# A change to a kernel

A Trainium2 kernel in raw Bass. Each change is traced through the code before it is run; then its result is given, and at the end why.

## The inputs

From the reference program:

~~~python
kernel_name = 'mk_xattn_ffn_d1_seqx_r2_6e580a'
~~~

The reference program's inputs, by name, type and shape:

~~~text
x: float32 [4, 2048, 512]
ctx_1024: float32 [4, 154, 512]
L0_xattn_Wq: float32 [512, 512]
L0_xattn_bq: float32 [512]
L0_xattn_Wk: float32 [512, 512]
L0_xattn_bk: float32 [512]
L0_xattn_Wv: float32 [512, 512]
L0_xattn_bv: float32 [512]
L0_xattn_Wo: float32 [512, 512]
L0_xattn_bo: float32 [512]
L0_ffn_w1: float32 [2048, 512]
L0_ffn_conv_w: float32 [2048, 1, 3]
L0_ffn_conv_b: float32 [2048]
L0_ffn_w2: float32 [512, 2048]
~~~

## The kernel

This version passes the check below. Parts that the changes do not touch are left out, as marked.

~~~python
from contextlib import ExitStack
import concourse.bass as bass
from concourse import mybir
ALU = mybir.AluOpType
ACT = mybir.ActivationFunctionType
AX = mybir.AxisListType
F32 = mybir.dt.float32
F16 = mybir.dt.float16
F8 = mybir.dt.float8e4
P = 128
HALF = 1536.0
ROUND = 1.5 * 2.0 ** 23
# ... lines 13 to 17 left out
def build(nc, x, ctx_in, Wq, bq, Wk, bk, Wv, bv, Wo, bo, w1, conv_w, conv_b, w2, out):
    NBATCH, L, D = x.shape
    S = ctx_in.shape[1]
    CH = w1.shape[0]
    HD = 32
    NG = D // P
    J = P // HD
    H = NG * J
    KT = D // P
    CT = CH // P
    TB = 512
    TT = TB // P
    BPB = L // TB
    NB = NBATCH * BPB
# ... lines 32 to 35 left out
    PAIR = 2 * S
    CG = CT // 4
    NS = NG * (J + 1)
    assert D == 512 and S0 < S <= SA and BPB == 4 and CG == 4 and TT == 4
    xf = x.rearrange("b l d -> (b l) d")
    of = out.rearrange("b l d -> (b l) d")
    kh_d = nc.dram_tensor("kh_scratch", (P, NG, SK), F16).ap()
    kl_d = nc.dram_tensor("kl_scratch", (P, NG, SK), F16).ap()
    v_d = nc.dram_tensor("v_scratch", (SK, D), F32).ap()
    fx_d = nc.dram_tensor("fx_scratch", (3 * NB + 1, D), F32).ap()
    def at(t, per, k):
        return t * per + k
    with ExitStack() as ctx:
        def sb(name, shape, dt):
            return ctx.enter_context(nc.sbuf_tensor(name, shape, dt))
        def sem(name):
            return ctx.enter_context(nc.semaphore(name))
        identf = sb("identf", [P, P], F32)
        identh = sb("identh", [P, P], F16)
        onesf = sb("onesf", [P, P], F32)
        maskq = sb("maskq", [P, 2, S], F16)
        maskk = sb("maskk", [P, S], F16)
        maskt = sb("maskt", [P, S], F16)
        negh = sb("negh", [P, P], F16)
        onesh = sb("onesh", [P, TB], F16)
        mhalf = sb("mhalf", [P, TT], F32)
        WqT = sb("WqT", [P, 2, KT, D], F16)
        WoT = sb("WoT", [P, 2, KT, D], F16)
        w1T = sb("w1T", [P, KT, CH], F8)
        w2T = sb("w2T", [P, CT, D], F8)
# ... lines 66 to 68 left out
        csum2 = sb("csum2", [P, D], F16)
# ... lines 70 to 72 left out
        kB = sb("kB", [P, NG, J * S], F16)
        kst = sb("kst", [3 * HD + 1, H, SA], F16)
        va = sb("va", [P, H, HV], F32)
        vt = sb("vt", [P, NG, J * HV], F32)
        xr = sb("xr", [P, 5, TT, D], F32)
        xn = sb("xn", [P, TT, D], F32)
        hl = sb("hl", [P, 2, KT, TB], F16)
        qhl = hl
        qs = sb("qs", [P, H, TB], F16)
        pexp = sb("pexp", [P, 3, TB], F32)
        osb = sb("osb", [P, NG, TB], F32)
        xqT = sb("xqT", [P, KT, TB], F16)
        srow = sb("srow", [P, TB], F32)
        h = sb("h", [P, CT // 2, TB, 2], F32)
        GW = TB + 2
# ... lines 88 to 92 left out
        pm = sb("pm", [P, TB], F32)
        hqb = sb("hqb", [P, CT, TB], F16)
        r2 = sb("r2", [P, TB], F32)
# ... lines 96 to 109 left out
        negm = sb("negm", [P, TT, H], F16)
        negmT = sb("negmT", [H, TB], F16)
        ps = ctx.enter_context(nc.psum_tensor("ps", [P, 8, 512], F32))
        A = [ps[:, i, :] for i in range(6)]
        F = [ps[:, 6 + i, :] for i in range(2)]
        TURN = [A[0], A[1], A[4], A[5]]
        OT = [A[5], A[4], F[0], F[1]]
        OB = [A[4], A[5], F[0], F[1]]
        YB = [A[4], A[5], F[1], A[5]]
# ... lines 119 to 125 left out
        fxr = osb[0:N3, 0, :]
        fx2 = osb[0:NF, 1, :]
        fxq = osb[0:N3, 2, :].bitcast(F16)[:, 0:D]
        fxT = osb[:, 3, :].bitcast(F16)[:, 0:KT * N3].rearrange("p (k t) -> p k t", k=KT)
        fg = xnf[:, 0:CT * N3].rearrange("p (c t) -> p c t", c=CT)
        fh = xnf[:, 640:640 + CT * NF].rearrange("p (c t) -> p c t", c=CT)
        fhq = xnf[:, 896:1024].bitcast(F16)[:, 0:CT * NF].rearrange("p (c t) -> p c t", c=CT)
        fsr = xnf[:, 1024:1024 + N3]
        fpm = xnf[:, 1088:1088 + NF]
        fst = xnf[0:N3, 1152:1158]
        fmv = xnf[0:N3, 1160:1162]
        fnw = xnf[0:N3, 1164:1168]
        fq = xnf[0:N3, 1168:1172]
        fm2 = xnf[0:NF, 1176:1181]
        def ring(t):
            return xr[:, (t + 4) % 5]
        def ybank(s, i):
            if s == NB - 1:
                return A[i]
            if s == NB:
                return (A[4], A[5], A[2], A[3])[i]
            if s == NB + 1:
                return (A[4], A[5], A[3], F[1])[i]
            return YB[i]
        def spread_bo(s):
            return pm if s == -1 else srow
        def centred(i):
# ... lines 153 to 161 stand in the diff
            return h[:, c // 2, :, c % 2]
# ... lines 163 to 169 stand in the diff
            return xn[:].rearrange("p i d -> p (i d)").bitcast(F16)[:, k * TB:(k + 1) * TB]
        stage = h[:].rearrange("p a t e -> p (a t e)")
        wnat = stage[:, 0:4 * KT * D].rearrange("p (w i k) -> p w i k", w=4, i=KT)
        w1nat = stage.rearrange("p (c k) -> p c k", k=D)
        w2nat = stage.rearrange("p (i c) -> p i c", c=CH)
        w1tern = hqb[:]
        w2tern = hqb[:].rearrange("p c t -> p (c t)").rearrange("p (i c) -> p i c", c=CH)
        qsv = qs[:].rearrange("p h t -> p (h t)")
        WkT = qsv[:, 0:2 * KT * D].rearrange("p (a k n) -> p a k n", a=2, k=KT)
        WvT = w2T[:].rearrange("p c d -> p (c d)").bitcast(F16).rearrange("p (a k n) -> p a k n", a=2, k=KT)
        xrv = xr[:].rearrange("p a i d -> p (a i d)")
        ctxm = xrv[:, 0:NBATCH * D].rearrange("p (b d) -> p b d", b=NBATCH)
        ctxt = xrv[0:S1, NBATCH * D:2 * NBATCH * D].rearrange("p (b d) -> p b d", b=NBATCH)
        ctxT = xrv[:, 4096:4096 + KT * SK].bitcast(F16).rearrange("p (a k s) -> p a k s", a=2, k=KT)
        kvrow = srow[0:2].bitcast(F16)[:, 0:2 * D].rearrange("p (a t) -> p a t", a=2)
        dg = qsv.bitcast(F32)[:, 0:3 * 7 * P].rearrange("p (n k j) -> p n k j", n=7, k=3)
        khl = hqb[:, CT // 2:CT, :].rearrange("p c t -> p (c t)")
        vsb = osb[:]
        V_AT = (0, 1, 2, 3, 0)
        const_ok = sem("const_ok")
        ctx_ld = sem("ctx_ld")
        w_ld = [sem(f"w_ld{w}") for w in range(4)]
        small_in = sem("small_in")
        brow_in = sem("brow_in")
        bo_in = sem("bo_in")
        ba_ok = sem("ba_ok")
# ... lines 196 to 224 left out
        xth = sem("xth")
        xtl = sem("xtl")
        q_ok = sem("q_ok")
        qh_ok = sem("qh_ok")
        ql_ok = sem("ql_ok")
        q_in = sem("q_in")
        sq_ok = sem("sq_ok")
        mx_ok = sem("mx_ok")
        mt_ok = sem("mt_ok")
        mtc = sem("mtc")
        m_in = sem("m_in")
        s_ok = sem("s_ok")
        e_ok = sem("e_ok")
        pv_ok = sem("pv_ok")
        rz_ok = sem("rz_ok")
        at_ok = sem("at_ok")
        ot_ok = sem("ot_ok")
        ah_ok = sem("ah_ok")
        al_ok = sem("al_ok")
        op_ok = sem("op_ok")
        x2_ok = sem("x2_ok")
        sv_ok = sem("sv_ok")
        zx_ok = sem("zx_ok")
        za_ok = sem("za_ok")
        ln2 = sem("ln2")
# ... lines 250 to 257 stand in the diff
        fx_in = sem("fx_in")
        fx_dve = sem("fx_dve")
        fx_pw = sem("fx_pw")
        fx_act = sem("fx_act")
        fx_pe = sem("fx_pe")
        h1_ok = sem("h1_ok")
        g_ok = sem("g_ok")
        nb_ok = sem("nb_ok")
        dg_ok = sem("dg_ok")
        cv_ok = sem("cv_ok")
        c0_ok = sem("c0_ok")
        c1_ok = sem("c1_ok")
        c2_ok = sem("c2_ok")
        c2m_ok = sem("c2m_ok")
        c2p_ok = sem("c2p_ok")
        si_ok = sem("si_ok")
        pm_ok = sem("pm_ok")
        pmt_ok = sem("pmt_ok")
        fm = sem("fm")
        r2_ok = sem("r2_ok")
        r2c = sem("r2c")
        u_ok = sem("u_ok")
        v_ok = sem("v_ok")
        hq_ok = sem("hq_ok")
        y_ok = sem("y_ok")
        of_ok = sem("of_ok")
# ... lines 284 to 337 left out
        def _(sp):
            for i, b in enumerate((bk, bv)):
                sp.dma_start(osb[0:1, i, :], b.rearrange("(a d) -> a d", a=1)).then_inc(brow_in, 16)
# ... lines 341 to 350 left out
            def load_x(t):
                sp.dma_start(ring(t), xf[bass.ds(t * TB, TB), :].rearrange("(i p) d -> p i d", p=P)
# ... lines 353 to 383 left out
            def slot(s, m, batch_of):
                do_q, do_a, do_f, do_m = stages(s)
                def store_rows(rows=range(TT)):
                    for i in rows:
                        sp.wait_ge(out_ok, at(s, 4, i + 1 - 8))
                        sp.dma_start(of[bass.ds((s - 2) * TB + i * P, P), :], ring(s - 2)[:, i, :]).then_inc(stored, 16)
# ... lines 390 to 403 left out
                elif do_q:
# ... lines 405 to 415 left out
                            sp.wait_ge(v_out[1], 64)
                        fetch_k(batch_of + 1)
                        fetch_v(batch_of + 1)
                if s == 0:
                    for i in range(KT):
                        sp.wait_ge(w_f16, CG * (i + 1))
                        sp.dma_start(w2nat[:, i], w2[i * P:(i + 1) * P, :]).then_inc(w_in[i], 16)
                if do_q:
                    if s == 0:
                        sp.wait_ge(su_kv, 2 * NG + 1 + NBATCH)
                    elif s > 0:
                        sp.wait_ge(g_ok, at(s, CT, 0))
                    sp.dma_start(spread_bo(s)[:], bo.rearrange("(a d) -> a d", a=1).to_broadcast([P, D])).then_inc(bo_in, 16)
                    sp.wait_ge(qh_ok, at(s, NG, 2 * NG))
                    sp.wait_ge(ql_ok, at(s, NG, 2 * NG))
                    if do_a:
                        sp.wait_ge(s_ok, at(s, NS, NS))
                    for j in range(J):
                        for part, which in enumerate((0, 1, 0)):
                            sp.dma_start(qs[part * HD:(part + 1) * HD, j:H:J, :],
                                         qhl[j * HD:(j + 1) * HD, which, :, :]).then_inc(q_in, 16)
                if s == -1:
                    sp.wait_ge(su_kvh, 2 * NG + 3)
                    store_v(1)
                if do_a:
                    sp.wait_ge(x2_ok, at(s, TT, TT))
# ... lines 442 to 447 stand in the diff
                    for n, cols in enumerate((slice(0, LATE), slice(LATE, TB))):
                        sp.wait_ge(mtc, at(s, 2, 3 + n))
                        sp.dma_start(qs[3 * HD:3 * HD + 1, :, cols], negmT[:, cols]).then_inc(m_in, 16)
                if late_results(s):
                    store_rows(range(2, TT))
                if s == -1:
                    for b in (2, 3):
                        sp.wait_ge(su_kvh, 2 * NG + 2 + b)
                        store_v(b)
# ... lines 457 to 463 stand in the diff
                                     ).then_inc(fx_in, 16)
                if s == NB + 1:
                    sp.wait_ge(stored, 64 * (NB - 1))
                    sp.wait_ge(fx_dve, 26)
                    for bb in range(NBATCH):
                        sp.dma_start(of.rearrange("(n t) d -> n t d", t=TB)[4 * bb:4 * bb + 3, TB - 1, :],
                                     fx2[3 * bb:3 * bb + 3, :]).then_inc(stored, 16)
                    for i in range(TT):
                        sp.wait_ge(out_ok, at(s, 4, i + 1 - 8))
                        sp.dma_start(of[(s - 2) * TB + i * P:(s - 2) * TB + (i + 1) * P, :],
                                     ring(s - 2)[:, i, :]).then_inc(stored, 16)
                elif s == NB:
                    store_rows()
            slots(slot)
            sp.wait_ge(stored, 64 * (NB - 1) + 16 * NBATCH + 16 * TT)
        @block.gpsimd
        def _(pool):
            gp = nc.gpsimd
            gp.memset(onesh[:], 1.0).then_inc(const_ok, 1)
            gp.memset(identf[:], 0.0).then_inc(const_ok, 1)
            pool.wait_ge(const_ok, 2)
            gp.affine_select(out=identf[:], in_=identf[:], compare_op=ALU.not_equal, fill=1.0, base=0,
                             pattern=[[-1, P]], channel_multiplier=1).then_inc(const_ok, 1)
            gp.memset(identh[:], 0.0).then_inc(const_ok, 1)
            gp.memset(onesf[:], 1.0).then_inc(const_ok, 1)
            gp.memset(va[:], 1.0).then_inc(const_ok, 1)
# ... lines 490 to 503 left out
            gp.affine_select(out=identh[:], in_=identh[:], compare_op=ALU.not_equal, fill=1.0, base=0,
# ... lines 505 to 522 left out
            def slot(s, m, batch_of):
                do_q, do_a, do_f, do_m = stages(s)
# ... lines 525 to 527 left out
                for c in range(CT):
                    if do_q and c == 0:
# ... lines 530 to 534 left out
                    if do_f and c in TAP.pool(s):
                        pool.wait_ge(c1_ok, mid(s, c))
                        right = g[:, c % 4, 2:TB + 2]
                        gp.tensor_tensor(right, right, cw[:, c, 2:3].to_broadcast([P, TB]), ALU.mult).then_inc(c2m_ok, 1)
                        pool.wait_ge(c2m_ok, TAP.done(s, c))
                        gp.tensor_tensor(hc(c), hc(c), right, ALU.add).then_inc(c2p_ok, 1)
                if do_q:
# ... lines 542 to 555 left out
        def _(pe):
            mm, tp = nc.tensor.matmul, nc.tensor.transpose
            pe.wait_ge(const_ok, 1)
            for _ in range(WARM):
                mm(F[0], onesh[:, 0:P], onesh[:], start=True, stop=True)
            pe.wait_ge(const_ok, 3)
            def keep_warm(bank, n):
                for _ in range(n):
                    mm(bank, onesh[:, 0:P], onesh[:], start=True, stop=True)
            def split_products(bank, terms, **kw):
                n = len(terms)
                for i, (a, b_) in enumerate(terms):
                    r = mm(bank, a, b_, start=i == 0, stop=i == n - 1, **kw)
# ... lines 569 to 575 left out
            for k in range(KT):
                for half in range(2):
                    bank_free(n)
                    for bb in range(2):
                        b_ = 2 * half + bb
                        tp(TURN[n % 4][:, bb * S:bb * S + P], ctxm[:, b_, k * P:(k + 1) * P], identf[:])
                        r = tp(TURN[n % 4][:, bb * S + P:(bb + 1) * S], ctxt[:, b_, k * P:(k + 1) * P], identf[0:S1, 0:S1])
                    r.then_inc(su_tp, 1)
                    n += 1
            def turn_weight(n):
# ... lines 586 to 589 left out
                for i in range(KT):
                    r = tp(TURN[n % 4][:, i * P:(i + 1) * P], wnat[:, w, i, k * P:(k + 1) * P], identf[:])
# ... lines 592 to 624 left out
            def v_main(b, ns=range(len(V_TERMS) + 1)):
                bank = A[4 + (b == 2)]
                if b >= 1 and ns[0] == 0:
                    pe.wait_ge(su_kvh, 2 * NG + b)
                for n in ns:
                    if n < len(V_TERMS):
                        i, a, c = V_TERMS[n]
                        mm(bank, ctxT[:, c, i, b * S:b * S + P], WvT[:, a, i, :], start=n == 0, stop=False)
                    else:
                        mm(bank, onesh[0:2, 0:P], kvrow[:, 1, :], start=False, stop=True).then_inc(su_kv, 1)
            def w_sums(w):
                pe.wait_ge(w_abs, 5 * (w + 1))
                mm(F[w][:, 0:1], onesf[:], mw[:, w, 0:1], start=True, stop=True).then_inc(w_sum, 1)
            def w1_turn(c):
# ... lines 639 to 643 left out
                bank = halves(F[c % 2], 512)
                if c < 12:
                    keep_warm(F[c % 2], 2 if c < 4 else 1)
                for k in range(KT):
                    r = tp(bank[:, k * P:(k + 1) * P], w1tern[:, c, k * P:(k + 1) * P], identh[:])
                r.then_inc(w_tp, 1)
            def w2_turn(c):
# ... lines 651 to 656 left out
                bank = halves(A[4 + c % 2], 512)
                for k in range(KT):
                    r = tp(bank[:, k * P:(k + 1) * P], w2tern[:, k, c * P:(c + 1) * P], identh[:])
                r.then_inc(w_tp, 1)
            def w2_colsums():
                pe.wait_ge(x2_ok, at(1, TT, TT))
                pe.wait_ge(w_f16, CT + KT)
                for i in range(KT):
                    r = mm(F[1][:, i * P:(i + 1) * P], wrow[:, i:i + 1].to_broadcast([P, P]), identf[:], start=True, stop=True)
                r.then_inc(w_cs, 1)
            def slot(s, m, batch_of):
                do_q, do_a, do_f, do_m = stages(s)
# ... lines 669 to 672 left out
                def score(i):
                    gi, j = divmod(i, J + 1)
                    bank = A[i % 2]
# ... lines 676 to 685 left out
                    if j < J:
                        hh = gi * J + j
                        r = mm(bank, kst[:, hh, 0:P], qs[0:3 * HD + 1, hh, :], start=True, stop=True)
                        if first:
                            r = mm(bank[:, 0:P], identh[:], maskk[:, 0:P], start=False, stop=True, skip_group_check=True)
                    else:
                        for q in range(J):
                            hh = gi * J + q
                            r = mm(bank[q * HD:(q + 1) * HD, :], kst[:, hh, P:SA], qs[0:3 * HD + 1, hh, :],
                                   start=True, stop=True, tile_position=(0, q * HD))
                        if first:
                            r = mm(bank[:, 0:S], identh[:], maskt[:], start=False, stop=True, skip_group_check=True)
# ... lines 698 to 712 left out
                        rhs = vt[:, gi, :]
                        if j < J:
                            o = o[:, j * HV:(j + 1) * HV]
                            rhs = va[:, gi * J + j, :]
                        r = mm(o, pr[:, t * P:(t + 1) * P], rhs, start=j == 0 and t % 2 == 0, stop=j == J, skip_group_check=True)
                    r.then_inc(pv_ok, 1)
                def mm1(c):
                    for k in range(KT):
                        r = mm(F[(c + 1) % 2], w1T[:, k, c * P:(c + 1) * P], xqT[:, k, :], start=k == 0, stop=k == KT - 1)
                    r.then_inc(h1_ok, 1)
                def conv(c):
                    n = CONV.index(c)
                    if n == 0:
                        pe.wait_ge(dg_ok, 3 * len(CONV))
                    if n >= 2:
                        pe.wait_ge(si_ok, at(s, CT, CONV[n - 2] + 1 - CT))
                    pe.wait_ge(g_ok, at(s, CT, c + 1 - CT))
                    for k in (1, 2, 0):
                        if k == 0:
                            pe.wait_ge(nb_ok, at(s, CT, c + 1 - CT))
                        r = mm(conv_bank(c), dg[:, n, k, :], g[:, c % 4, k:TB + k], start=k == 1, stop=k == 0)
                    r.then_inc(cv_ok, 1)
                def mm1_when_free(c):
                    pe.wait_ge(g_ok, at(s, CT, c - 1 - CT))
                    mm1(c)
                def mm1_ahead(c):
# ... lines 739 to 749 stand in the diff
                    for k in range(KT):
                        r = tp(halves(A[0], KT * N3)[:, k * N3:(k + 1) * N3], fxq[:, k * P:(k + 1) * P], identh[0:N3, 0:N3])
                    r.then_inc(fx_pe, 1)
                    mm(A[1][:, 0:N3], fq[:, 0:1].to_broadcast([N3, P]), identf[0:N3, 0:N3], start=True, stop=True).then_inc(fx_pe, 1)
                def fix_mm1():
                    pe.wait_ge(fx_act, 2)
                    for c in range(CT):
                        for k in range(KT):
                            r = mm(A[4 + c // 8][:, (c % 8) * N3:(c % 8 + 1) * N3], w1T[:, k, c * P:(c + 1) * P], fxT[:, k, :],
                                   start=k == 0, stop=k == KT - 1)
                    r.then_inc(fx_pe, 1)
                def fix_turn_pm():
                    pe.wait_ge(fx_dve, 19)
                    tp(A[0][0:NF, 0:P], fpm, identf[:]).then_inc(fx_pe, 1)
                def fix_scales():
                    pe.wait_ge(fx_dve, 24)
                    mm(A[1][:, 0:NF], fm2[:, 3:4].to_broadcast([NF, P]), identf[0:NF, 0:NF], start=True, stop=True).then_inc(fx_pe, 1)
                def fix_mm2():
                    pe.wait_ge(fx_act, 5)
                    mm(A[1][0:NF, :], negh[0:1, 0:NF], csum2[0:1, :], start=True, stop=False)
                    for c in range(CT):
                        r = mm(A[1][0:NF, :], fhq[:, c, :], w2T[:, c, :], start=False, stop=c == CT - 1)
                    r.then_inc(fx_pe, 1)
                def turn_x(ks):
                    for k in ks:
# ... lines 775 to 780 left out
                        for i in range(TT):
                            r = tp(A[k][:, i * P:(i + 1) * P], xn[:, i, k * P:(k + 1) * P], identf[:])
# ... lines 783 to 790 left out
                def turn_o():
                    pe.wait_ge(at_ok, at(s, NG, NG))
                    for k in range(NG):
# ... lines 794 to 798 left out
                        for t in range(TT):
                            r = tp(OT[k][:, t * P:(t + 1) * P], osb[:, k, t * P:(t + 1) * P], identf[:])
                        r.then_inc(ot_ok, 1)
                def project_out(i, k):
                    if i == 0 and k != 1:
                        pe.wait_ge(al_ok, at(s, NG, max(k + 1, 2)))
                    bank = OB[i]
                    for n, (a, part) in enumerate(((0, ah), (0, al), (1, ah))):
                        r = mm(bank, part(k)[:, i * P:(i + 1) * P], WoT[:, a, k, :], start=k == 0 and n == 0,
# ... lines 808 to 810 left out
                def query_scores(i, k):
                    mq = (m + 1) % BPB
                    n = i * NG + k
                    if n == 0:
                        if m == BPB - 1:
                            pe.wait_ge(kb_in, at(batch_of + 1, 64, 64))
                        pe.wait_ge(qh_ok, at(s, NG, 2 * NG))
                        pe.wait_ge(ql_ok, at(s, NG, 2 * NG))
                    if n >= 2:
                        pe.wait_ge(mx_ok, at(s, 16, 16 + n - 1))
                    masked = mq == 0 and i < 2
                    for half in range(2):
                        bank = A[2 * (n % 2) + half][:, 0:PAIR]
                        r = mm(bank, qhl[:, 0, k, i * P:(i + 1) * P], kB[:, k, half * PAIR:(half + 1) * PAIR],
                               start=True, stop=True)
                        if masked:
                            o = bank.rearrange("p (e s) -> p e s", s=S)[:, :, i * P:S]
                            r = mm(o, identh[:], maskq[:, i, i * P:S].unsqueeze(1).to_broadcast([P, 2, S - i * P]),
                                   start=False, stop=True, skip_group_check=True)
                    r.then_inc(sq_ok, 1)
                def turn_maxima(tiles):
                    last = tiles[-1] == TT - 1
                    pe.wait_ge(mx_ok, at(s, 16, 16 + NG * (tiles[-1] + 1)))
                    if not last and do_f:
                        pe.wait_ge(r2c, at(s, 1, 0))
                    bank = halves(A[0] if last else F[0], TB)
# ... lines 837 to 852 stand in the diff
                        pe.wait_ge(r2c, at(s, 1, 0))
                    for i in range(TT):
                        r = mm(row_bank(s)[:, i * P:(i + 1) * P], qm1[:, 0, i:i + 1].to_broadcast([P, P]), identf[:], start=True, stop=True)
                    r.then_inc(sr_ok, 1)
                def turn_pm():
                    pe.wait_ge(pm_ok, at(s, 3, 2 if s == NB else 0))
                    if do_a:
                        pe.wait_ge(x2_ok, at(s, TT, 3))
                    for i in range(TT):
                        r = tp(F[0][:, i * P:(i + 1) * P], pm[:, i * P:(i + 1) * P], identf[:])
                    r.then_inc(pmt_ok, 1)
                def spread_scales():
                    pe.wait_ge(fm, at(s, 5, 0))
                    for i in range(TT):
                        r = mm(F[0][:, i * P:(i + 1) * P], qm2[:, 3, i:i + 1].to_broadcast([P, P]), identf[:], start=True, stop=True)
                    r.then_inc(r2_ok, 1)
                def mm2(i, cs=range(CT)):
                    bank = ybank(s, i)
                    if cs[0] == 0:
                        if i == 0:
                            pe.wait_ge(hq_ok, at(s, CT, -CT))
                        if late_results(s):
                            pe.wait_ge(of_ok, at(s - 2, TT, i + 1))
                        else:
                            if s == NB and i == 0:
                                pe.wait_ge(fx_dve, 14)
                            if s == NB and i == 2:
                                pe.wait_ge(si_ok, at(s, CT, CONV[-1] + 1 - CT))
                            mm(bank, negh[0:1, :], csum2[0:1, :], start=True, stop=False)
                    for c in cs:
                        r = mm(bank, hq(c)[:, i * P:(i + 1) * P], w2T[:, c, :], start=False, stop=c == CT - 1,
# ... lines 884 to 888 left out
                for c in range(CT):
# ... lines 890 to 893 left out
                    if do_a:
                        for i in score_tiles(c):
                            score(i)
                            if s == 0 and 1 <= i <= 4:
                                keep_warm(F[0], 2)
# ... lines 899 to 911 left out
                    if do_q and c == LASTU + 2:
# ... lines 913 to 920 left out
                for k in range(NG):
                    if do_q:
# ... lines 923 to 939 left out
                    fix_turn_pm()
                    mm2(2, range(0, 8))
                    fix_scales()
                    mm2(2, range(8, CT))
                    mm2(3, range(0, 8))
                if do_f:
                    turn_pm()
                if s == NB:
                    mm2(3, range(8, CT))
                if s == NB - 1:
                    mm2(1, range(4, CT))
                elif do_a and do_m:
                    mm2(0)
                    mm2(1)
                if s == 1:
                    for c in range(CT // 2):
                        w2_turn(c)
                if do_f:
                    spread_scales()
                if s == NB:
                    fix_mm2()
                if s == 1:
                    for c in range(CT // 2, CT):
                        w2_turn(c)
                if do_a and do_m and s != NB - 1:
                    mm2(2, range(0, 8))
# ... lines 966 to 972 stand in the diff
                    mm1_ahead(1)
                for n in range(0 if s == NB - 1 else TT * NG):
                    if do_q:
                        query_scores(n // NG, n % NG)
                    if s == -1 and n >= 3:
                        v_main(2, (n - 3,))
                    if s == 1 and n == 0:
                        w2_colsums()
                    if do_a and do_m:
                        if n < 4:
                            mm2(2, range(8 + 2 * n, 10 + 2 * n))
                        elif n < 13:
# ... lines 985 to 994 stand in the diff
                        mm(ybank(s, i), negh[0:1, :], csum2[0:1, :], start=True, stop=False)
                    for c in range(CT):
                        pe.wait_ge(hq_ok, at(s, CT, c + 1 - 2 * CT))
                        for i in range(TT):
                            r = mm(ybank(s, i), hq(c)[:, i * P:(i + 1) * P], w2T[:, c, :], start=False, stop=c == CT - 1)
                            if c == CT - 1:
                                r.then_inc(y_ok, 1)
                if do_q:
                    turn_maxima(range(TT - 1, TT))
                if s == -1:
                    v_main(3)
                if do_a and s != NB - 1:
                    spread_row()
                    mm1_ahead(0)
                    mm1_ahead(1)
            slots(slot)
        @block.scalar
        def _(act):
            def copy(o, i, **kw):
                return nc.scalar.activation(o, i, ACT.Copy, **kw)
            n = 0
            for k in range(KT):
                for half in range(2):
                    act.wait_ge(su_tp, n + 1)
                    copy(ctxT[:, 0, k, half * PAIR:(half + 1) * PAIR], TURN[n % 4][:, 0:PAIR]).then_inc(su_hi, 1)
                    n += 1
            def weight_high(n):
# ... lines 1022 to 1024 left out
                copy(WT[:, 0, k, :], TURN[n % 4][:, :], scale=ws).then_inc(su_hi, 1)
            for n in range(2 * KT, 3 * KT):
                weight_high(n)
            def k_high(u):
# ... lines 1029 to 1035 left out
                copy(khl[:, o:o + PAIR], A[2 + u % 2][:, 0:PAIR], scale=HD ** -0.5 / WS).then_inc(su_kvh, 1)
            def v_copy(b):
                bank = A[5] if b in (-1, 2) else A[4]
# ... lines 1039 to 1043 left out
                for rows in (slice(bb * HD, bb * HD + S1) for bb in range(NBATCH)) if b < 0 else (slice(0, P),):
                    r = copy(vsb[rows, V_AT[b + 1], :], bank[rows, :], scale=1.0 / WS)
                r.then_inc(su_kvh, 1)
            def w_round(w, i):
                part = stage[:, i * 4 * D:(i + 1) * 4 * D]
                act.wait_ge(w_scale, 3 * (w + 1))
                copy(part, part, bias=ROUND, scale=mw[:, w, 2:3]).then_inc(w_add, 1)
            def w1_half(c):
# ... lines 1052 to 1058 left out
                copy(w1tern[:, c, :], w1nat[:, c, :], bias=-ROUND, accum_out=bias1[:, c:c + 1]).then_inc(w_f16, 1)
            def w2_half(i):
# ... lines 1061 to 1063 left out
                copy(w2tern[:, i, :], w2nat[:, i, :], bias=-ROUND, accum_out=wrow[:, i:i + 1]).then_inc(w_f16, 1)
            def w2_copy(c):
                act.wait_ge(w_tp, CT + c + 1)
                copy(w2T[:, c, :], halves(A[4 + c % 2], 512), saturate=False).then_inc(w_out, 1)
            def slot(s, m, batch_of):
                do_q, do_a, do_f, do_m = stages(s)
# ... lines 1070 to 1074 left out
                def neighbours(c):
                    first = G0 + (c % 4) * GW
                    last = first + TB
                    act.wait_ge(g_ok, at(s, CT, c + 1 - CT))
                    if m % 2 == 1:
                        old = G1 + CT if m == 1 else G1 + c
                        copy(gall[:, c:first + 1:first - c], gall[:, last:old + 1:old - last]).then_inc(nb_ok, 1)
                    else:
                        keep = G1 + c
                        copy(gall[:, first:keep + 1:keep - first], gall[:, c:last + 1:last - c]).then_inc(nb_ok, 1)
                def tap0(c):
# ... lines 1086 to 1089 left out
                    nc.scalar.activation(hc(c), g[:, c % 4, 0:TB], ACT.Identity, bias=cb[:, c:c + 1],
# ... lines 1091 to 1105 left out
                def r2_copy():
                    act.wait_ge(r2_ok, at(s, 1, 0))
                    copy(r2[:], F[0]).then_inc(r2c, 1)
                def srow_copy():
                    act.wait_ge(sr_ok, at(s, 1, 1))
                    if do_q:
                        act.wait_ge(ba_ok, at(s, TT, 2 * TT))
                    copy(srow[:], row_bank(s)).then_inc(src, 1)
                def rounded(c):
# ... lines 1115 to 1121 left out
                    copy(hq(c), hc(c), bias=HALF).then_inc(hq_ok, 1)
                def rounded_late(c):
# ... lines 1124 to 1126 left out
                    copy(hq(c), hc(c), bias=HALF).then_inc(hq_ok, 1)
# ... lines 1128 to 1139 left out
                def x_high(k):
# ... lines 1141 to 1144 left out
                    copy(hl[:, 0, k, :], A[k]).then_inc(xth, 1)
# ... lines 1146 to 1150 left out
                def centre(i):
# ... lines 1152 to 1154 left out
                    nc.scalar.activation(centred(i), ring(s)[:, i, :], ACT.Identity, bias=sum2[:, i:i + 1],
                                         scale=-float(D)).then_inc(zx_ok, 1)
                def square(i):
                    act.wait_ge(zx_ok, at(s, TT, i + 1))
                    nc.scalar.activation(osb[:, i, :], centred(i), ACT.Square, scale=1.0 / D,
                                         accum_out=sq2[:, i:i + 1]).then_inc(sv_ok, 1)
                def offset(i):
# ... lines 1162 to 1165 left out
                    copy(ybank(s, i), csum2[:], scale=-HALF).then_inc(of_ok, 1)
                def at_high(k):
                    act.wait_ge(ot_ok, at(s, NG, k + 1))
                    copy(ah(k), OT[k]).then_inc(ah_ok, 1)
# ... lines 1170 to 1179 left out
                for c in range(CT + 1):
# ... lines 1181 to 1183 left out
                    if s == NB and c == 10:
                        act.wait_ge(fx_pe, 2)
                        copy(fxT.rearrange("p k t -> p (k t)"), halves(A[0], KT * N3)).then_inc(fx_act, 1)
                        copy(fsr, A[1][:, 0:N3]).then_inc(fx_act, 1)
# ... lines 1188 to 1203 left out
                    if do_q and do_a and c in (9, 10):
                        normalise1(2 * (c - 9))
                    if do_q and c == LASTU + 1:
# ... lines 1207 to 1228 left out
                if s == NB:
                    act.wait_ge(fx_dve, 25)
                    copy(fhq, fh, bias=HALF).then_inc(fx_act, 1)
                if do_q:
# ... lines 1233 to 1258 left out
                if s == 1:
                    for c in range(CT // 2):
                        w2_copy(c)
                if s == NB - 1:
                    diagonals(5, 7)
                if do_f:
                    r2_copy()
                if s == 1:
                    for c in range(CT // 2, CT):
                        w2_copy(c)
                if do_a:
                    act.wait_ge(ln2, at(s, 10, 10))
                    for i in range(TT):
                        nc.scalar.activation(hlq(i), ring(s)[:, i, :], ACT.Identity, bias=qb[:, 1, i:i + 1],
                                             scale=qm1[:, 3, i:i + 1]).then_inc(xq_ok, 1)
                if late_results(s):
                    offset(3)
                if do_f and s != NB - 1:
                    for c in range(early(s) if do_a else CT):
                        rounded(c)
                if s == 1:
                    act.wait_ge(w_cs, 1)
                    copy(csum2[:], F[1]).then_inc(csum_ok, 1)
                if do_q:
                    act.wait_ge(mt_ok, at(s, 2, 3))
                    if do_a:
# ... lines 1285 to 1293 stand in the diff
                if s == -1:
                    v_copy(2)
                    v_copy(3)
                if do_a:
                    srow_copy()
                if s == NB - 1:
                    for c in range(early(s)):
                        rounded(c)
            slots(slot)
        @block.vector
        def _(dve):
            ve = nc.vector
            dve.wait_ge(brow_in, 32)
            ve.tensor_scalar(osb[0:1, 0:2, :], osb[0:1, 0:2, :], WS, None, ALU.mult).then_inc(bias_ok, 1)
            dve.wait_ge(bias_ok, 1)
            ve.tensor_copy(kvrow[0:1, :, :], osb[0:1, 0:2, :]).then_inc(bias_ok, 1)
            dve.wait_ge(bias_ok, 2)
            ve.tensor_tensor(hqb[0:1, 0:2, :], osb[0:1, 0:2, :], kvrow[0:1, :, :], ALU.subtract).then_inc(bias_ok, 1)
            n = 0
            for k in range(KT):
                for half in range(2):
                    dve.wait_ge(su_hi, n + 1)
                    o = slice(half * PAIR, (half + 1) * PAIR)
                    ve.tensor_tensor(ctxT[:, 1, k, o], TURN[n % 4][:, 0:PAIR], ctxT[:, 0, k, o], ALU.subtract).then_inc(su_lo, 1)
                    n += 1
            def weight_low(n):
# ... lines 1320 to 1333 left out
            def w_part(i):
                return stage[:, i * 4 * D:(i + 1) * 4 * D]
            def w_abssum(w, i):
                dve.wait_ge(w_in[i], 16 * (w + 1))
                ve.tensor_reduce(wsum[:, i * 4:(i + 1) * 4], w_part(i).rearrange("p (c k) -> p c k", k=D), AX.X, ALU.add,
# ... lines 1339 to 1342 left out
            def w_scales(w):
                dve.wait_ge(w_sum, w + 1)
                ve.tensor_scalar(mw[:, w, 1:2], F[w][:, 0:1], 1.0 / (CH * D), EPS, ALU.mult, ALU.max).then_inc(w_scale, 1)
# ... lines 1346 to 1351 left out
            def w1_copy(c):
                dve.wait_ge(w_tp, c + 1)
                ve.tensor_copy(w1T[:, :, c * P:(c + 1) * P], halves(F[c % 2], 512).rearrange("p (k n) -> p k n", k=KT),
# ... lines 1355 to 1367 left out
            def slot(s, m, batch_of):
                do_q, do_a, do_f, do_m = stages(s)
# ... lines 1370 to 1390 left out
                def dequant(c):
# ... lines 1392 to 1400 left out
                    ve.scalar_tensor_tensor(out=g[:, c % 4, 1:TB + 1], in0=F[(c + 1) % 2], scalar=bias1[:, c:c + 1],
# ... lines 1402 to 1465 left out
                def taps(c):
                    dve.wait_ge(c0_ok, mid(s, c))
                    ve.scalar_tensor_tensor(out=hc(c), in0=g[:, c % 4, 1:TB + 1], scalar=cw[:, c, 1:2],
                                            in1=hc(c), op0=ALU.mult, op1=ALU.add).then_inc(c1_ok, 1)
                    if c in TAP.dve(s):
                        dve.wait_ge(c1_ok, mid(s, c))
                        ve.scalar_tensor_tensor(out=hc(c), in0=g[:, c % 4, 2:TB + 2], scalar=cw[:, c, 2:3],
# ... lines 1473 to 1486 left out
                    ve.tensor_tensor(pm[:], pm[:], o[:], ALU.max).then_inc(pm_ok, 1)
                def scales2():
                    dve.wait_ge(pmt_ok, at(s, 1, 0))
                    ve.tensor_reduce(qm2[:, 0, :], F[0].rearrange("p (i n) -> p i n", n=P),
                                     AX.X, ALU.max).then_inc(fm, 1)
                    dve.wait_ge(fm, at(s, 5, 1 - 5))
                    ve.tensor_scalar(qm2[:, 1, :], qm2[:, 0, :], EPS, None, ALU.max).then_inc(fm, 1)
                    dve.wait_ge(fm, at(s, 5, 2 - 5))
                    ve.reciprocal(qm2[:, 2, :], qm2[:, 1, :]).then_inc(fm, 1)
                    ve.tensor_scalar(s2[:, (m + 1) % 2, :], qm2[:, 1, :], mw[:, 1, 3:4], None, ALU.mult).then_inc(fm, 1)
                    dve.wait_ge(fm, at(s, 5, 4 - 5))
                    if s != 1:
                        dve.wait_ge(r2_ok, at(s, 1, -1))
                    ve.tensor_scalar(qm2[:, 3, :], qm2[:, 2, :], QMAX, None, ALU.mult).then_inc(fm, 1)
                def x_low(k):
                    dve.wait_ge(xth, at(s, KT, KT + k + 1))
                    ve.tensor_tensor(hl[:, 1, k, :], A[k], hl[:, 0, k, :], ALU.subtract).then_inc(xtl, 1)
                def q_low(k):
                    dve.wait_ge(qh_ok, at(s, NG, NG + k + 1))
                    ve.scalar_tensor_tensor(out=qhl[:, 1, k, :], in0=A[k], scalar=bqc[:, k:k + 1], in1=qhl[:, 0, k, :],
                                            op0=ALU.add, op1=ALU.subtract).then_inc(ql_ok, 1)
                def attention(k):
                    dve.wait_ge(pv_ok, at(s, NS, (J + 1) * (k + 1)))
                    ve.reciprocal(rz[:, k], opair(k)[:, :, :, HD]).then_inc(rz_ok, 1)
                    if k == 0 and s == 0:
# ... lines 1512 to 1518 stand in the diff
                def at_low(k):
                    dve.wait_ge(ah_ok, at(s, NG, k + 1))
                    ve.tensor_tensor(al(k), OT[k], ah(k), ALU.subtract).then_inc(al_ok, 1)
                def residual(i):
                    if i == 0 and do_m:
                        dve.wait_ge(fx_out[m % 2], at(s, 16, -16 * (m % 2)))
                    dve.wait_ge(op_ok, at(s, TT, i + 1))
                    dve.wait_ge(ba_ok, at(s, TT, i + 1))
                    ve.scalar_tensor_tensor(out=ring(s)[:, i, :], in0=OB[i], scalar=1.0 / WS, in1=ring(s)[:, i, :],
                                            op0=ALU.mult, op1=ALU.add, accum_out=sum2[:, i:i + 1]).then_inc(x2_ok, 1)
                def centred_max(i):
                    dve.wait_ge(zx_ok, at(s, TT, i + 1))
                    ve.tensor_reduce(qx[:, i:i + 1], centred(i), AX.X, ALU.max, apply_absolute_value=True).then_inc(za_ok, 1)
                def maximum(i, k):
                    n = i * NG + k
                    dve.wait_ge(sq_ok, at(s, 16, 16 + n + 1))
                    if n == 0 and do_a:
                        dve.wait_ge(mt_ok, at(s, 2, 2))
                    banks = ps[:, 2 * (n % 2):2 * (n % 2) + 2, 0:PAIR].rearrange("p b (e s) -> p b e s", s=S)
                    ve.tensor_reduce(negm[:, i, k * J:(k + 1) * J].rearrange("p (b e) -> p b e", b=2), banks,
                                     AX.X, ALU.max, negate=True).then_inc(mx_ok, 1)
                def scaled(c):
                    dve.wait_ge(r2c, at(s, 1, 0))
                    ve.tensor_tensor(hc(c), hc(c), r2[:], ALU.mult).then_inc(v_ok, 1)
                def norm2():
                    dve.wait_ge(sv_ok, at(s, TT, TT))
                    ve.tensor_scalar(nw2[:, 0, :], sq2[:], 1.0 / D, EPS, ALU.mult, ALU.add).then_inc(ln2, 1)
                def quantise():
# ... lines 1547 to 1551 left out
                    ve.scalar_tensor_tensor(out=qm1[:, 0, :], in0=qx[:], scalar=1.0 / D, in1=nw2[:, 2, :],
# ... lines 1553 to 1562 left out
                    ve.scalar_tensor_tensor(out=qb[:, 0, :], in0=sum2[:], scalar=-1.0 / D, in1=qm1[:, 3, :],
# ... lines 1564 to 1566 left out
                def result(i):
# ... lines 1568 to 1570 left out
                    bank = ybank(s, i)
                    ve.scalar_tensor_tensor(out=ring(s - 2)[:, i, :], in0=bank, scalar=s2[:, m % 2, i:i + 1],
# ... lines 1573 to 1587 left out
                for c in range(CT + 2):
# ... lines 1589 to 1606 left out
                    if do_q and do_a and c == 0:
                        norm1_part(0)
                    if do_q and do_f and c == 13:
# ... lines 1610 to 1613 left out
                    if do_q and do_a and c == 1:
# ... lines 1615 to 1617 left out
                    if do_q and do_a and c == 2:
# ... lines 1619 to 1621 left out
                    if do_q and c == 13:
# ... lines 1623 to 1668 left out
                if s > 0 and do_q:
# ... lines 1670 to 1676 left out
                if s > 0 and do_q:
# ... lines 1678 to 1706 left out
                for n in range(8 if s == 0 else 0, TT * NG):
                    if do_q:
# ... lines 1709 to 1734 left out
~~~

## The check

Each version is built for the chip and then run in the instruction-level simulator with its race detector on. The run must end, and the outputs must be finite and agree with the reference within bounds. A version can fail by a data race, a semaphore race, a deadlock, NaN or inf, wrong values, a read of memory that it has not written, or a refusal by the build. The simulator fills memory that was never written with NaN and refuses most reads of bytes that still belong to an earlier tile.

## Change 1, to the kernel above

~~~diff
--- before.py
+++ after.py
@@ -153,9 +153,6 @@
             return xn[:, (i + 2) % 4, :]
         def halves(bank, n):
             return bank.bitcast(F16)[:, 0:n]
-        def xq_half(s, k):
-            bank = A[4] if k < 2 else A[5] if s == NB - 1 else F[0]
-            return bank.bitcast(F16)[:, (k % 2) * TB:(k % 2 + 1) * TB]
         def row_bank(s):
             return F[0] if s == NB - 1 else A[2]
         def hc(c):
@@ -163,7 +160,7 @@
         def hq(c):
             return hqb[:, c, :]
         def hlq(i):
-            return osb[:, i, :].bitcast(F16)[:, 0:2 * D:2]
+            return osb[:, i, :].bitcast(F16)[:, 0:D]
         def ah(k):
             return pexp[:].rearrange("p a t -> p (a t)").bitcast(F16)[:, k * TB:(k + 1) * TB]
         def al(k):
@@ -250,8 +247,7 @@
         pw2 = sem("pw2")
         xq_ok = sem("xq_ok")
         dgs_ok = sem("dgs_ok")
-        xqt_ok = sem("xqt_ok")
-        xqc = sem("xqc")
+        xq_turned = sem("xq_turned")
         sr_ok = sem("sr_ok")
         src = sem("src")
         fx_out = [sem("fx_out_even"), sem("fx_out_odd")]
@@ -442,6 +438,10 @@
                     sp.dma_start(fx_d[bass.ds(3 * s, 2), :], ring(s)[P - 2:P, TT - 1, :]).then_inc(fx_out[m % 2], 16)
                     sp.dma_start(fx_d[3 * NB:3 * NB + 1, :] if s == 0 else fx_d[bass.ds(3 * s - 1, 1), :],
                                  ring(s)[0:1, 0, :]).then_inc(fx_out[m % 2], 16)
+                if do_a:
+                    for i in range(TT):
+                        sp.wait_ge(xq_ok, at(s, TT, i + 1))
+                        sp.dma_start(xqT[:, :, i * P:(i + 1) * P], hlq(i), transpose=True).then_inc(xq_turned, 16)
                 if do_m and do_a:
                     store_rows(range(2 if late_results(s) else TT))
                 if do_q:
@@ -457,7 +457,7 @@
                 if s == NB:
                     for q in fx_out:
                         sp.wait_ge(q, 16 * NB)
-                    sp.wait_ge(xqt_ok, KT * NB)
+                    sp.wait_ge(xq_turned, 16 * TT * NB)
                     for bb in range(NBATCH):
                         sp.dma_start(fxr[9 * bb:9 * bb + 9, :], fx_d[12 * bb:12 * bb + 9, :]).then_inc(fx_in, 16)
                         sp.dma_start(fx2[3 * bb:3 * bb + 3, :], fx_d[12 * bb:12 * bb + 9, :].rearrange("(m r) d -> m r d", r=3)[:, 1, :]
@@ -739,11 +739,13 @@
                     if c == 0:
                         if s == 1:
                             pe.wait_ge(csum_ok, 1)
-                        pe.wait_ge(xqc, at(s, KT, KT))
+                        pe.wait_ge(xq_turned, at(s, 16 * TT, 16 * TT))
                         if do_m and s != NB - 1:
                             pe.wait_ge(out_ok, at(s, 4, 3 - 8))
                     if c == 1 and s == NB - 1:
                         pe.wait_ge(src, at(s, 1, 1))
+                    if c == 1 and do_q:
+                        pe.wait_ge(mtc, at(s, 2, 3))
                     mm1(c)
                 def fix_turn():
                     pe.wait_ge(fx_act, 1)
@@ -837,16 +839,6 @@
                     for i in tiles:
                         r = tp(bank[0:H, i * P:(i + 1) * P], negm[:, i, :], identh[:])
                     r.then_inc(mt_ok, 1)
-                def turn_xq(ks):
-                    for k in ks:
-                        if k == 0:
-                            pe.wait_ge(xq_ok, at(s, TT, TT))
-                        if k == 2 and do_q:
-                            pe.wait_ge(mtc, at(s, 2, 3))
-                        bank = xq_half(s, k)
-                        for i in range(TT):
-                            r = tp(bank[:, i * P:(i + 1) * P], hlq(i)[:, k * P:(k + 1) * P], identh[:])
-                        r.then_inc(xqt_ok, 1)
                 def spread_row():
                     pe.wait_ge(dgs_ok, at(s, 1, 1))
                     if s == NB - 1:
@@ -966,7 +958,6 @@
                 if s == NB - 1:
                     mm2(2)
                     mm2(3, range(0, 11))
-                    turn_xq(range(KT))
                     spread_row()
                     mm2(3, range(11, CT))
                     mm1_ahead(0)
@@ -985,10 +976,6 @@
                             mm2(3, MM2_LAST[n - 4])
                     if do_q and n == 13:
                         turn_maxima(range(0, TT - 1))
-                    if do_a and n in (13, 14):
-                        turn_xq((n - 13,))
-                    if do_a and n == 15:
-                        turn_xq((2, 3))
                 if s == NB + 1:
                     pe.wait_ge(out_ok, at(s, 4, 4 - 12))
                     for i in range(TT):
@@ -1285,9 +1272,6 @@
                         act.wait_ge(m_in, at(s, 32, 32))
                     copy(negmT[:, 0:LATE], halves(F[0], TB)[0:H, 0:LATE]).then_inc(mtc, 1)
                 for k in range(KT):
-                    if do_a:
-                        act.wait_ge(xqt_ok, at(s, KT, k + 2 - k % 2))
-                        copy(xqT[:, k, :], xq_half(s, k)).then_inc(xqc, 1)
                     if do_q and k == KT - 2:
                         act.wait_ge(mt_ok, at(s, 2, 4))
                         copy(negmT[:, LATE:TB], halves(A[0], TB)[0:H, LATE:TB]).then_inc(mtc, 1)
@@ -1512,7 +1496,7 @@
                         for q in v_out:
                             dve.wait_ge(q, 64)
                     elif k == 0:
-                        dve.wait_ge(xqt_ok, at(s, KT, 0))
+                        dve.wait_ge(xq_turned, at(s, 16 * TT, 0))
                     dve.wait_ge(rz_ok, at(s, NG, k + 1))
                     ve.tensor_tensor(osb[:, k, :].rearrange("p (u e d) -> p u e d", u=2, d=HD), opair(k)[:, :, :, 0:HD],
                                      rz[:, k].unsqueeze(3).to_broadcast([P, 2, 2 * J, HD]), ALU.mult).then_inc(at_ok, 1)
~~~

### Trace

1. The hunks in order.
 - `xq_half` is removed (PSUM views on A[4], A[5], F[0]).
 - `hlq(i)` goes from every second F16 of `osb[:, i, :]` to the first D=512 F16.
 - Semaphores `xqt_ok` and `xqc` give way to `xq_turned`.
 - SP gains four transposing DMAs per `do_a` slot, from `hlq(i)` to `xqT[:, :, i*P:(i+1)*P]`, each adding 16.
 - The SP wait before the fix loads becomes `16 * TT * NB`.
 - `mm1_ahead` waits on `xq_turned`, and for c == 1 on `mtc`.
 - `turn_xq`, its calls and the ACT copies into `xqT` go.
 - `attention(0)` on DVE waits on `xq_turned`.

2. Shape and legality of the DMA. `osb` is [P, NG, 512] F32, so one row i is 2048 bytes; the bitcast gives 1024 F16 and `0:D` takes the first 1024 bytes. The source is [128, 512] F16, dense. The destination is [128, 4, 128], with k stepping 1024 bytes and i stepping 256 bytes. The Trainium skill's DMA page asks for HWDGE, a 2-byte dtype, an SBUF destination, 32-byte alignment and partitions in multiples of 16. SP issues it, F16 is 2 bytes, and offsets 0, 256, 512, 768 plus k*1024 are multiples of 32 within the tensor. Later destination dims step inside a partition, as they must. A full transpose of [128, 512] is [512, 128], and the [p, k, t] form holds row k*128+p at partition p, block k. That is what `mm1` reads: `xqT[:, k, :]` against `w1T[:, k, ...]`. Whether the builder orders the three dims so is not printed; element counts agree, 65536 on each side.

3. Source bytes. Who writes `hlq(i)`? ACT: `nc.scalar.activation(hlq(i), ring(s)[:, i, :], ...).then_inc(xq_ok, 1)`, with 512 outputs for 512 inputs. SP waits `at(s, TT, i + 1)`: for s=0 it is 1 to 4, for s=5 it is 21 to 24. Each DMA starts after its own tile. The earlier writer `square(i)` into `osb` increments `sv_ok`; DVE's `norm2` waits for all four and ACT waits `ln2` before `hlq`. The writes are ordered.

4. Does the next writer of `osb` wait for the DMA reads? DVE's `attention(0)` in slot s waits `at(s, 64, 0)`: s=1 needs 64, the four DMAs of slot 0; s=5 needs 320. Slot 0 takes the `v_out` branch and has no earlier transpose. The fix loads into `fxr` (osb) wait 64*NB, and slots 0 to NB-1 are the `do_a` slots, matching the old constant `KT * NB`. Closed by those waits.

5. Can the count be met by different increments? The DMA page warns that two DMAs sharing a semaphore may fill an intermediate count. Here each wait is for the whole total of everything issued. Slot s+1 transposes need `xq_ok` of s+1, which needs DVE past `attention` of s+1 and its wait, and PE past `mm1_ahead` of slot s, since `dequant` of slot s+1 uses its products. No later DMA can top up an earlier wait.

6. Does the DMA overwrite `xqT` while PE still reads it? In slot s the products c = 2 to 15 read the old `xqT`. DVE's `dequant` consumes each F bank in its c loop, and the `g` write there is `g_ok`'s data. Norm and quantise come after that loop on DVE, then `ln2`, then ACT's `xq_ok`, then SP. The chain PE, DVE, ACT, SP covers all 16 products; the products for c = 0 and 1 were made a slot earlier.

7. Reader side. `mm1_ahead(0)` waits `at(s, 64, 64)`: 64 for s=0, 64*NB for s=NB-1. All four token blocks and all k have landed; `mm1_ahead(1)` follows on the same queue.

8. Waits lost with `turn_xq`. It carried PE's `xq_ok` and the `mtc` wait before F[0] was overwritten. `mm1(1)` writes F[(1+1)%2] = F[0], where `turn_maxima(range(0, TT-1))` sits until ACT copies `negmT[:, 0:LATE]`. The new wait is `mtc >= at(s, 2, 3)`: s=0 gives 3, meaning two from slot -1 and the first of slot 0. That is precisely the F[0] copy. For s=NB-1, without `do_q`, F[0] is the row bank and the `src` wait covers it. F[1] for `mm1(0)` keeps `csum_ok` and `out_ok`; at s=0 the residual's F[1] read precedes `ln2`.

9. What did `xqc` imply besides? The old fourth copy came after ACT's A[0] copy into `negmT[:, LATE:TB]`, so PE knew A[0] was free. Now it does not at `mm1_ahead`. Does the next `score(0)`, writing A[0], know? It reads `qs[0:3*HD+1]`, whose last row comes by the `m_in` DMA after SP's wait for `mtc` 3+n. The wait itself is left out. Slot -1 has no `do_a`, hence never had `xqc`, yet slot 0 scores use A[0] from there; so the score must carry its own ordering through `m_in`.

10. Banks A[4] and A[5]. Before, ACT reads of A[4] ended before `xqc`; those reads are gone. The last of the remaining reads are results (A[4] row 0, covered by `out_ok` count 3 at `mm1_ahead(0)`), slot 1's `w2_copy`, which ACT issues before `hlq` and so before `xq_ok`, and the residual before `ln2`. Row 3 in A[5] was not covered by `xqc` in the ordinary slots either, because `xq_half` used A[4] and F[0] there; its wait is elsewhere and unchanged.

11. `spread_row` writes A[2] after `turn_maxima(last)` has waited on all 16 `mx_ok`, so the query banks are read out. At s=NB-1 it writes F[0] after `r2c`. Nothing depended on `turn_xq`.

12. Deadlock? SP now stops at `xq_ok` before `store_rows` and before the two `m_in` DMAs. What does `xq_ok` need? ACT through `r2_copy` and `ln2`; DVE through residuals; PE through `turn_pm` and `spread_scales`. The `q_in` and `bo_in` loads are issued earlier on SP. ACT's `m_in` wait `at(s, 32, 32)` asks for the previous slot's copies and stands after `hlq`. PE meets `xq_turned` only at the slot's end, or at NB-1 after work that needs no later SP action. No cycle appears.

13. Two transposing streams would corrupt each other by the DMA page. All four transposes and every later one are issued from SP, and no other transposing DMA is printed.

14. Forecast. The riskiest access is the DMA into `xqT` against old `mm1` reads, closed by `ln2` to `xq_ok`; next comes the A[0] order, closed by the row fetched under `m_in`. The remaining doubt is the builder's acceptance and dim order of the three-dim transpose output. A pass is the likely result.

Verdict before the run: it passes the check (chance of passing: 77 in 100).

### Result

The version passed the check. It also gave the right result on a Trainium2 chip.

## Why change 1 passed

A near version failed with a data race:

~~~text
PsumBankConflict: PSUM bank conflict (core 0): PE WRITE(ps) and the earlier Activation READ(ps) both use PSUM bank 6, partitions 0-31, and nothing orders them: the earlier instruction is Activation instruction #131 and engine PE is only synchronized with Activation instructions through #130.
Prior Instruction I-11727 : ACT Activation wait:S[m_in]>=32 out=[dt.float16@negmT_set:[[512, 16], [1, 384]]] in=[dt.float16@ps_set+6144:[[8192, 16], [1, 384]], 0, 1, 0] func=ActivationFunctionType.Copy  update:S[mtc]++1
[cut]
~~~

From that version to this one:

~~~diff
--- before.py
+++ after.py
@@ -745,4 +745,6 @@
                     if c == 1 and s == NB - 1:
                         pe.wait_ge(src, at(s, 1, 1))
+                    if c == 1 and do_q:
+                        pe.wait_ge(mtc, at(s, 2, 3))
                     mm1(c)
                 def fix_turn():
~~~

The easiest place to break is bank F[0], which is `ps[:, 6, :]`. `turn_maxima(range(0, TT - 1))` leaves the transposed maxima there, ACT copies them out with `copy(negmT[:, 0:LATE], halves(F[0], TB)[0:H, 0:LATE]).then_inc(mtc, 1)`, and `mm1_ahead(1)` then writes `F[(c + 1) % 2]`, F[0] for c = 1. The removed `turn_xq` held a wait on `mtc` at k == 2, and the removed `xqc` copies came after this copy on ACT. `xq_turned` counts DMAs that need only `xq_ok`, which ACT raises before the copy, so it orders nothing here.

The added `pe.wait_ge(mtc, at(s, 2, 3))` restores the order: at s = 0 it asks for 3, two copies from slot -1 and the first of slot 0.

The near version lacks just those two lines. Its message names the ACT read: bank 6, `wait:S[m_in]>=32` (slot 0), F16 offset 6144 = 6 * 1024, 16 partitions, 384 columns, update of `mtc`. PE was ordered only through #130, one short of #131. The PE write is not named; it is likely `mm1(1)`. The checker's message decides the rule, and the Trainium skill's PSUM page agrees: two engines on one bank and quadrant must be kept apart by a semaphore.

The trace in hindsight. The forecast was right. Step 8 decided it: it found the lost `mtc` wait, the F[0] target of `mm1(1)` and the count of 3. Step 9 rested on the left-out wait before `score`, step 10 on an `elsewhere` wait for row 3 in A[5], and step 6 on partly left-out lines of `dequant` and `quantise`. Step 2 left open whether the builder accepts the three-dim transposed destination and orders it as `mm1` reads it; the simulator pass and the right result on the chip settle that for this shape. The simulator's pass also closes the A[0] and A[5] doubts as far as its race detector goes.

To carry over. When a DMA transpose replaces PE transposes and their PSUM copies, list the waits that went with the removed code, and check that the next PE write to each shared bank still waits for the other engine's last read of it.
